# A change to a kernel

A Trainium2 kernel in raw Bass. Each change is traced through the code before it is run; then its result is given, and at the end why.

## The inputs

From the reference program:

~~~python
kernel_name = 'mk_seq_preln_d1_jaxref_r8_18ed53'
~~~

The reference program's inputs, by name, type and shape:

~~~text
L0_attn_x: float32 [4, 512, 128]
L0_attn_W_kqv: float32 [128, 384]
L0_attn_m: float32 [16, 1, 1]
L0_ffn_Wqkv: float32 [6, 128, 3072]
L0_ffn_q_scale: float32 [6, 64]
L0_ffn_k_scale: float32 [6, 64]
L0_ffn_Wo: float32 [6, 1024, 128]
L0_ffn_ln_g: float32 [6, 128]
L0_ffn_ln_b: float32 [6, 128]
L0_ffn_W1: float32 [6, 128, 682]
L0_ffn_b1: float32 [6, 682]
L0_ffn_W2: float32 [6, 341, 128]
L0_ffn_b2: float32 [6, 128]
~~~

## The kernel

This version passes the check below. Parts that the changes do not touch are left out, as marked.

~~~python
from contextlib import ExitStack
import numpy as np
import concourse.bass as bass
from concourse import mybir
F32 = mybir.dt.float32
F32R = mybir.dt.float32r
BF16 = mybir.dt.bfloat16
ALU = mybir.AluOpType
ACT = mybir.ActivationFunctionType
AX_X = mybir.AxisListType.X
P = 128
SEQS, TOK, D = 4, 512, 128
CHUNKS = TOK // P
HEADS = 16
GLOBAL_DIM = D // HEADS
GROUP = 4
# ... lines 17 to 24 left out
WINDOW = 32
QK_SCALE = 8.0
HALF_P = P // 2
REACH = HALF_P + WINDOW
NEAR = CHUNKS * REACH
TILES = 2 * CHUNKS
GPB = HEADS // GROUP
HALF_HEAD = DIM_HEAD // 2
FFN = int(D * 4 * 2 / 3)
FFN_TILES = [(j * P, min(P, FFN - j * P)) for j in range(-(-FFN // P))]
NF = len(FFN_TILES)
BODIES = DEPTH * SEQS
LN_EPS = 1e-5
MASKED = -1e30
NORM_SHIFT = 20
NORM_CAP = 1e12
LN_EXP = "natural_log_exp_and_others"
# ... lines 42 to 48 stand in the diff
    t = np.arange(TOK, dtype=np.float32)
    freqs = t[:, None] * inv_freq[None, :]
    freqs = np.concatenate([freqs, freqs], -1)
    base = ((half + np.float32(0.4 * DIM_HEAD)) / np.float32(1.4 * DIM_HEAD)).astype(np.float32)
    power = ((t - TOK // 2) / np.float32(WINDOW // 2)).astype(np.float32)
    scale = base[None, :] ** power[:, None]
    scale = np.concatenate([scale, scale], -1).astype(np.float32)
    inv = np.float32(1.0) / scale
    tables = [np.cos(freqs) * scale * np.float32(QK_SCALE), np.sin(freqs) * scale * np.float32(QK_SCALE),
              np.cos(freqs) * inv, np.sin(freqs) * inv]
    return np.stack([np.tile(x[:, 0:HALF_HEAD].T, (GROUP, 1)) for x in tables], 1).astype(np.float32)
def shape_constants():
    i = np.arange(P)[:, None]
    causal = np.where(np.arange(P)[None, :] <= i, 0.0, MASKED)
    here = np.arange(HALF_P)[:, None]
# ... lines 64 to 85 left out
    k_pos = ((row == 3 * n) | (row == 3 * n + 1))[:, None] * pos + (row == MAX_ROW)[:, None]
    q_m_hi, q_m_lo = (row == 3 * n), (row == 3 * n + 1)
    k_m_hi, k_m_lo = (row == 3 * n + 2), (row == 3 * n + 3)
    to_q = np.float32(float(D) ** -0.5)
    cols = np.stack([to_q * low_q, low_k, to_q * (real - 2 * low_q), real - 2 * low_k, q_m_hi, q_m_lo,
                     -1.0 * k_m_hi, -1.0 * k_m_lo,
                     np.full(P, LN_EPS), np.full(P, 2.0 ** -64), np.full(P, 0.5 * NORM_SHIFT * np.log(2.0)),
                     np.zeros(P)], 1).astype(np.float32)
    wide = np.concatenate([squares, q_pos, k_pos, cols], 1).astype(np.float32)
    return masks, blocks, np.ascontiguousarray(wide)
LOW_Q, LOW_K, SIGN_Q, SIGN_K, M_HI_Q, M_LO_Q, M_HI_K, M_LO_K, C_EPS, C_TINY, C_SHIFT, C_ZERO = range(12)
def build_program(nc, x, w_kqv, m, w_qkv, q_scale, k_scale, w_o, ln_g, ln_b, w_1, b_1, w_2, b_2,
                  rotary, masks, blocks, wide, out):
    with ExitStack() as ctx:
        def sb(name, shape, dt=F32):
# ... lines 101 to 107 stand in the diff
        mask_sb = sb("mask_sb", [P, 2 * HALF_P + 4 * NEAR + P], BF16)
        eye_half = mask_sb[:, 0:2 * HALF_P].rearrange("p (b n) -> p b n", b=2)
        near_first = mask_sb[:, 2 * HALF_P:2 * HALF_P + 2 * NEAR].rearrange("p (b n) -> p b n", b=2)
        near_mask = mask_sb[:, 2 * HALF_P + 2 * NEAR:2 * HALF_P + 4 * NEAR].rearrange("p (b n) -> p b n", b=2)
        eye16 = mask_sb[:, 2 * HALF_P + 4 * NEAR:2 * HALF_P + 4 * NEAR + P]
        blocks_sb = sb("blocks_sb", [P, 3, GROUP, P], BF16)
        eye_rows, causal_rows, causal_turned_rows = (blocks_sb[:, i, :, :] for i in range(3))
        ones16 = sb("ones16", [P, HALF_P], BF16)
        ones32 = sb("ones32", [P, SLOT])
        wide_sb = sb("wide_sb", [P, 3 * P + 2 * TOK + 12])
        eye, mean_w, head_ones = (wide_sb[:, i * P:(i + 1) * P] for i in range(3))
        q_pos = wide_sb[:, 3 * P:3 * P + TOK]
        k_pos = wide_sb[:, 3 * P + TOK:3 * P + 2 * TOK]
        def const(i, rows=P):
            return wide_sb[0:rows, 3 * P + 2 * TOK + i:3 * P + 2 * TOK + i + 1]
# ... lines 123 to 146 left out
        sq_sum = sb("sq_sum", [P, 2, TOK])
        ss_hi = sb("ss_hi", [P, TOK], F32R)
        ss_lo = sb("ss_lo", [P, TOK], F32R)
        ones_r = sb("ones_r", [P, P], F32R)
# ... lines 151 to 158 left out
        probs_t = sb("probs_t", [P, GROUP, NEAR])
# ... lines 160 to 168 left out
        mask_raw = by_cos[:].rearrange("p a b t -> p (a b t)")[:, 0:2 * HALF_P + 4 * NEAR + P]
# ... lines 170 to 184 left out
        part_hi = sq_sum[:, 0, :]
        scaled = sq_sum[:, 1, :]
# ... lines 187 to 194 left out
        row_max = probs_t[:].rearrange("p a b -> p (a b)")[:, 0:2 * TOK].rearrange("p (s c q) -> p s c q", s=2, c=CHUNKS)
        g_inv = sb("g_inv", [P, CHUNKS, GROUP])
        o_glob = r_norm[:, 1, :].rearrange("p (c d) -> p c d", c=CHUNKS)
        s_const = sem("const_loaded")
# ... lines 199 to 226 left out
        a_tn = sem("g_max_turned")
        a_qm = sem("g_max_in_rows")
        a_s2 = sem("g_scores_by_key")
        a_exp = sem("g_exp_ready")
        a_o = sem("g_attended_global")
        a_og = sem("g_group_out")
        a_ot = sem("g_group_turned")
        a_inv = sem("g_sums_inverted")
        a_oe = sem("g_heads_normed")
        a_x1 = sem("g_x_residual")
        a_yt = sem("g_y_turned")
        a_state = sem("g_state_ready")
        s_xin = sem("x_in_loaded")
        s_xs = sem("xs_ready")
        s_xhi = sem("xs_hi_written")
        s_p = [sem("q_proj"), sem("k_proj")]
        s_sq = [sem("q_squared"), sem("k_squared")]
        s_ss = [sem("q_squares_summed_and_parted"), sem("k_squares_summed")]
        s_lt = [sem("q_layer_tables"), sem("k_layer_tables")]
        s_tab = [sem("q_times_tables"), sem("k_times_tables")]
        s_rot = [sem("q_rotated"), sem("k_rotated")]
        s_n2 = [sem("q_norm2"), sem("k_norm2")]
        s_ln = [sem("q_ln"), sem("k_ln")]
        s_r = [sem("q_rnorm"), sem("k_rnorm")]
        s_fin = [sem("q_final"), sem("k_final")]
        s_v = sem("v_proj")
        s_ve = sem("v_out")
        s_s = sem("scores_for_max")
        s_mx = sem("max_ready")
        s_tm = sem("max_turned")
        s_nm = sem("max_row_ready")
        s_st = sem("turned_scores")
        s_e = sem("probs_ready")
        s_half = sem("attended_half")
        s_sums = sem("sums_attended")
# ... lines 262 to 287 left out
        O_BANK, TURN_BANK = bank[6], bank[7]
# ... lines 289 to 312 left out
        def ring_pair(phase, g, i):
            return ring[PLACE[phase, g, i] % 3]
        block = ctx.enter_context(nc.Block())
        @block.sync
        def _(sp):
            sp.dma_start(x_tok[:], x.rearrange("b (c p) d -> p (b c) d", p=P)).then_inc(s_x, 16)
            sp.dma_start(wide_sb[:], wide).then_inc(s_const, 16)
            sp.dma_start(mask_raw, masks).then_inc(s_const, 16)
            sp.dma_start(blocks_raw, blocks).then_inc(s_const, 16)
            sp.dma_start(wkqv_sb, w_kqv).then_inc(s_const, 16)
            sp.wait_ge(s_zero, 1)
            with nc.allow_non_contiguous_dma("sixteen numbers"):
                for r in range(3 * GLOBAL_DIM, 3 * GLOBAL_DIM + 4):
                    sp.dma_start(m_col[r:r + SLOT * (GROUP - 1) + 1:SLOT, :],
                                 m.rearrange("(g h) a b -> h (g a b)", g=GROUP)).then_inc(s_const, 16)
            sp.dma_start(rot_sb[:], rotary).then_inc(s_par, 16)
            def load_pair(l, pair):
                sp.dma_start(w_raw[:, pair % 2, :, :],
                             w_qkv[l, :, :].rearrange("d (t n) -> d t n", t=3)[:, :, pair * P:(pair + 1) * P]
                             ).then_inc(s_raw[pair % 2], 16)
            def load_wo(l):
                if not (isinstance(l, int) and l == 0):
# ... lines 335 to 339 left out
            def load_w1(l):
                if not (isinstance(l, int) and l == 0):
                    sp.wait_ge(s_w1s, l)
                sp.dma_start(w1_raw[:], w_1[l, :, :]).then_inc(s_w1, 16)
            def load_w2(l):
                if not (isinstance(l, int) and l == 0):
# ... lines 346 to 349 left out
            def load_input(g, s, ready=None):
                if not (isinstance(g, int) and g == 0):
# ... lines 352 to 357 left out
            def body(g, s, l_rest=None, l_w2=None, l_next=None, first=False, last=False):
# ... lines 359 to 362 left out
                elif not last:
# ... lines 364 to 377 left out
            for pair in range(PAIRS):
                if pair >= 2:
                    sp.wait_ge(s_w, pair - 1)
                load_pair(0, pair)
            with nc.allow_non_contiguous_dma("per-feature parameters, once"):
                for i, src in enumerate((q_scale, k_scale)):
                    cols = src.rearrange("l d -> d l")
                    for h in range(GROUP):
                        for half in range(2):
                            sp.dma_start(scales[h * SLOT:(h + 1) * SLOT, i, half, :],
                                         cols[half * HALF_HEAD:(half + 1) * HALF_HEAD, :]).then_inc(s_par, 16)
# ... lines 389 to 414 left out
        CONST_LOADS = 4 + 4
        @block.gpsimd
        def _(pool):
            pool.memset(m_col[:], 0.0).then_inc(s_zero, 1)
            def split_pair(l, pair):
                loads = 16 * (PAIRS // 2 * l + pair // 2 + 1)
                split = PAIRS * l + pair + 1
                pool.wait_ge(s_raw[pair % 2], loads)
                grp, at = divmod(pair, 2)
                at = slice(DIM_HEAD * at, DIM_HEAD * (at + 1))
                own = slice(pair * P, (pair + 1) * P)
                raw = w_raw[:, pair % 2, :, :]
# ... lines 427 to 433 left out
                for half in range(2):
                    pool.tensor_tensor(lo_half[:, :, half, :, :], raw_half[:, :, half, :, :],
                                       hi_half[:, :, half, :, :].bitcast(F32), ALU.subtract)
                pool.tensor_tensor(wv_lo[:, own], raw[:, V_W, :], wv_hi[:, own].bitcast(F32), ALU.subtract
                                   ).then_inc(s_w, 1)
            def sum_squares(n, i):
                pool.wait_ge(s_sq[i], n + 1)
                if not (isinstance(n, int) and n == 0):
                    pool.wait_ge(s_n2[i], n)
                pool.tensor_tensor(sq_sum[:, i, :], sq[:, i, 0, :], sq[:, i, 1, :], ALU.add).then_inc(s_ss[i], 1)
            def rotate(n, i, x):
                pool.wait_ge(s_tab[i], n + 1)
# ... lines 446 to 456 left out
            def shift_tokens(f):
                pool.wait_ge(f_mid, f + 1)
                if not (isinstance(f, int) and f == 0):
# ... lines 460 to 465 left out
            def split_w1(l):
                pool.wait_ge(s_w1, 16 * (l + 1))
                if isinstance(l, int) and l == 0:
# ... lines 469 to 473 left out
                pool.tensor_tensor(w1_lo[:], w1_raw[:], w1_hi[:].bitcast(F32), ALU.subtract).then_inc(s_w1s, 1)
            def body(g, age=2, l_next=None, last=False):
                for grp in range(GPB):
# ... lines 477 to 483 left out
                    if l_next is not None:
                        pool.wait_ge(s_p[1], n + 1)
                        pool.wait_ge(s_v, V_HALF * (2 * g + (1 if grp < GPB // 2 else 2)))
                        for pair in (2 * grp, 2 * grp + 1):
                            split_pair(l_next, pair)
                        if grp == 0:
                            pool.wait_ge(s_w, PAIRS * l_next + 2)
            pool.wait_ge(s_const, 16 * CONST_LOADS)
# ... lines 492 to 498 left out
            for pair in range(PAIRS):
                split_pair(0, pair)
# ... lines 501 to 516 left out
        def _(pe):
# ... lines 518 to 522 left out
            pe.wait_ge(s_const, 16 * CONST_LOADS)
            def ring_free(phase, g, i):
                at = PLACE[phase, g, i]
# ... lines 526 to 550 left out
            def project_group(g, k):
                s, grp = divmod(g, GROUP)
                turn_bank_free("qk", 2 * g + k)
                extra(EXTRA.get((g, k), 0))
# ... lines 555 to 560 left out
            def scores_by_query(g, i):
                c, pair = divmod(i, 2)
# ... lines 563 to 567 left out
                for j in range(2):
                    rows = slice(SLOT * (2 * pair + j), SLOT * (2 * pair + j + 1))
                    pe.matmul(dst[:, j, 0:n], qa[rows, g % GROUP, c * P:(c + 1) * P], ka[g % GROUP][rows, 0:n],
                              start=True, stop=False)
                for b in reversed(range(GROUP)):
                    for j in range(2):
                        rows = slice(SLOT * (2 * pair + j), SLOT * (2 * pair + j + 1))
# ... lines 575 to 583 left out
            def scores_by_key(g, i):
                c, pair = divmod(i, 2)
# ... lines 586 to 590 left out
                for j in range(2):
                    rows = slice(SLOT * (2 * pair + j), SLOT * (2 * pair + j + 1))
                    pe.matmul(dst[:, j, 0:n], ka[g % GROUP][rows, c * P:(c + 1) * P], qa[rows, g % GROUP, c * P:TOK],
                              start=True, stop=False)
                for b in range(GROUP):
                    for j in range(2):
                        rows = slice(SLOT * (2 * pair + j), SLOT * (2 * pair + j + 1))
# ... lines 598 to 666 left out
            def head_rows(r):
                return slice(SLOT * r, SLOT * (r + 1))
            def half(e):
                return slice(HALF_P * e, HALF_P * (e + 1))
            def q_bank_free(n, g, grp, age):
                if not (isinstance(n, int) and n == 0):
# ... lines 673 to 691 left out
            def max_banks_free(n, g, grp, age):
                if not (isinstance(n, int) and n == 0):
# ... lines 694 to 701 left out
            def keys_banks_free(n, g, grp, age, nxt):
                if grp == 0:
                    pe.wait_ge(s_ve, V_HALF * (2 * g + 1) + 1)
                if grp == 1:
                    pe.wait_ge(s_ve, V_HALF * (2 * g + 1) + 3)
                if grp == 2 and age > 1:
                    pe.wait_ge(f_he, NF * g - NF)
                if grp == 3 and nxt:
                    pe.wait_ge(s_ve, V_HALF * (2 * g + 2) + 2)
            def project(n, g, grp, i, parts=(0, 1)):
                if i == 0:
                    pe.wait_ge(s_w, PAIRS * (g // SEQS) + 2 * grp + 2)
                    if grp == 0:
                        pe.wait_ge(s_xs, g + 1)
                for x in parts:
                    mm = three(ring[2 + i][:, x, :], (wqk_hi[:, i, grp, x, :], wqk_lo[:, i, grp, x, :]), (xs_hi, xs_lo))
                if 1 in parts:
                    mm.then_inc(s_p[i], 1)
            def norm2_q(n):
                pe.wait_ge(s_tab[0], n + 1)
                pe.wait_ge(s_ss[0], Q_PARTS * n + 3)
                pe.matmul(bank[4], ones_r[:], ss_hi[:], start=True, stop=False)
                pe.matmul(bank[4], ones_r[:], ss_lo[:], start=False, stop=True).then_inc(s_n2[0], 1)
            def norm2_k(n):
                pe.wait_ge(s_tab[1], n + 1)
                pe.wait_ge(s_ss[1], n + 1)
                pe.matmul(bank[6], head_ones, sq_sum[:, 1, :], start=True, stop=True).then_inc(s_n2[1], 1)
            def value_tile(g, half_, c, b):
                if c == 0:
                    pe.wait_ge(s_w, PAIRS * (g // SEQS) + PAIRS // 2 * (half_ + 1))
                at = slice(half_ * INNER // 2, (half_ + 1) * INNER // 2)
                lhs = (xs_hi[:, c * P:(c + 1) * P], xs_lo[:, c * P:(c + 1) * P])
                three(bank[b], lhs, (wv_hi[:, at], wv_lo[:, at])).then_inc(s_v, 1)
            def upper_half(ap):
                return ap.bitcast(BF16)[:, 1::2]
            def max_scores(n):
                pe.wait_ge(s_fin[0], n + 1)
                pe.wait_ge(s_fin[1], n + 1)
                for b in range(2):
                    for e in range(2):
                        for r in range(GROUP):
                            pe.matmul(max_bank[r][half(e), 0:NEAR], eye_half[head_rows(r), b, :],
                                      (near_first, near_mask)[e][head_rows(r), b, :], start=(b == 0), stop=False)
                for c in range(CHUNKS):
                    for x in range(2):
# ... lines 747 to 754 left out
            def turn_max(n):
                pe.wait_ge(s_mx, 2 * n + 2)
                for c in range(CHUNKS):
                    mm = pe.matmul(bank[7][:, c * P:(c + 1) * P], neg_max[:, c, :], eye16, start=True, stop=True)
                mm.then_inc(s_tm, 1)
            def turned_scores(n, chunks):
                if chunks[0] == 0:
                    for b in range(2):
                        for e in range(2):
                            for r in range(GROUP):
                                pe.matmul(bank[r][half(e), 0:NEAR], eye_half[head_rows(r), b, :],
                                          near_mask[head_rows(r), b, :], start=(b == 0), stop=False)
                for c in chunks:
                    for x in range(2):
                        for e in range(2):
                            for r in range(GROUP):
                                at = HALF_P * (2 * c + e)
                                pe.matmul(bank[r][half(e), c * REACH:(c + 1) * REACH],
                                          k_fin[head_rows(r), x, WINDOW + at:WINDOW + at + HALF_P],
                                          q_fin[head_rows(r), x, at:at + REACH], start=False, stop=False)
            def take_maxima(n):
                pe.wait_ge(s_nm, n + 1)
                for e in range(2):
                    for r in range(GROUP):
                        row = slice(SLOT * r, SLOT * r + 1)
                        seen = neg_row[row, HALF_P * e:HALF_P * e + TOK].rearrange("p (c q) -> p c q", c=CHUNKS)
                        mm = pe.matmul(bank[r][half(e), 0:NEAR].rearrange("p (c q) -> p c q", c=CHUNKS),
                                       ones16[row, :], seen[:, :, 0:REACH], start=False, stop=True)
                mm.then_inc(s_st, 1)
            def attend_part(grp, x, e, dst, fresh):
                for i in range(CHUNKS):
                    tile = 2 * i + e
                    at = HALF_P * tile
                    q = min(REACH, TOK - at)
                    for r in range(GROUP):
                        head = GROUP * grp + r
                        first = head * DIM_HEAD + x * HALF_HEAD
                        w = ones32[half(e), :] if x == 2 else v_sb[half(e), i, first:first + HALF_HEAD]
                        yield (dst[head_rows(r), at:at + q], w, probs_t[half(e), r, i * REACH:i * REACH + q],
                               fresh and i == 0)
# ... lines 795 to 801 stand in the diff
                        pe.wait_ge(s_ve, V_HALF * (2 * g + 2))
                else:
                    pe.wait_ge(s_const, 16 * CONST_LOADS)
                    pe.wait_ge((s_half, s_sums)[phase - 1], n + 1)
                even, odd = ((2, 0), (1, 2), (0, 1))[phase]
# ... lines 807 to 812 stand in the diff
                            mm = pe.matmul(dst, w, p, start=start, stop=True, skip_group_check=True)
                mm.then_inc((s_half, s_sums, s_o)[phase], 1)
            def out_proj(f, half_, part):
                l = f // SEQS
                if half_ == 0 and part == 0:
                    pe.wait_ge(s_wo, 16 * 2 * GROUP * (l + 1))
                for a in (GPB * half_ + 2 * part, GPB * half_ + 2 * part + 1):
                    mm = pe.matmul(bank[(5, 7)[half_]], wo_sb[:, a, :], o_feat[:, a, :], start=(a % GPB == 0), stop=(a % GPB == GPB - 1))
                if part == 1:
                    mm.then_inc((f_wa, f_wb)[half_], 1)
            def mean(f):
                pe.wait_ge(f_sh, f + 1)
                pe.matmul(bank[5], mean_w, x_sh[:], start=True, stop=True).then_inc(f_mean, 1)
            def var(f):
                pe.wait_ge(f_sq, f + 1)
                pe.matmul(bank[5], mean_w, sq_f[:], start=True, stop=True).then_inc(f_var, 1)
            def up(f, i):
# ... lines 830 to 835 left out
                three(bank[(5, 3, 4, 7, 3, 6)[i]][0:n, :], (w1_hi[:, off:off + n], w1_lo[:, off:off + n]), (y_hi, y_lo)
                      ).then_inc(f_h, 1)
            def down(f, tiles):
# ... lines 839 to 842 left out
                for j in tiles:
                    n = FFN_TILES[j][1]
                    mm = pe.matmul(bank[5], w2_sb[0:n, j, :], gates[0:n, j, :], start=(j == 0), stop=(j == NF - 1))
                if tiles[-1] == NF - 1:
                    mm.then_inc(f_w2, 1)
            def body(g, age=2, last=False):
                f, old = g - 1, g - 2
                for grp in range(GPB):
                    n = GPB * g + grp
                    nxt = not (last and grp == GPB - 1)
# ... lines 853 to 855 left out
                    if nxt:
# ... lines 857 to 865 left out
                    if grp == 3 and nxt:
                        value_tile(g + 1, 0, 1, 6)
                    turn_max(n)
                    if not (isinstance(n, int) and n == 0):
                        pe.wait_ge(s_nrm, n)
                    turned_scores(n, (0, 1))
                    if nxt:
                        keys_banks_free(n, g, grp, age, nxt)
                        project(n + 1, gn, grp_n, 1, parts=(0,))
                        pe.wait_ge(s_nm, n + 1)
                        project(n + 1, gn, grp_n, 1, parts=(1,))
                    turned_scores(n, (2, 3))
                    take_maxima(n)
                    if nxt:
                        pe.wait_ge(s_tab[0], n + 2)
                    if grp == 0 and age > 1:
                        up(old, 0)
                    if grp == 1 and age > 0:
                        mean(f)
                    if grp == 2 and age > 0:
                        var(f)
                    if grp == 3 and nxt:
                        value_tile(g + 1, 0, 2, 5)
                    if nxt:
                        norm2_q(n + 1)
                    attend(n, g, grp, 0)
                    if grp == 0 and age > 1:
                        up(old, 1)
                    if nxt:
                        norm2_k(n + 1)
                    if grp == 0 and age > 0:
                        out_proj(f, 1, 0)
                    if grp == 1 and age > 1:
                        up(old, 3)
                    attend(n, g, grp, 1)
                    if grp == 0:
                        if age > 1:
                            pe.wait_ge(s_ln[0], n + 2)
                            up(old, 2)
                        if age > 0:
                            out_proj(f, 1, 1)
                    if grp == 1 and age > 1:
                        up(old, 4)
                    if grp == 2 and age > 1:
                        pe.wait_ge(f_ln, g)
                        down(old, range(NF))
                    if grp == 3 and nxt:
                        pe.wait_ge(s_ln[0], n + 2)
                        value_tile(g + 1, 0, 3, 4)
                    attend(n, g, grp, 2)
                    if grp == 0:
                        if age > 1:
                            pe.wait_ge(f_gelu, NF * g - NF - 2)
# ... lines 919 to 926 left out
                    if grp == 3:
                        if nxt:
# ... lines 929 to 936 left out
            norm2_k(0)
            pe.wait_ge(s_tab[0], 1)
# ... lines 939 to 975 left out
            for i in range(SEQS * CHUNKS // 4):
                if i >= 2:
                    pe.wait_ge(o_e, 4 * (i - 1))
                for c in range(4):
                    mm = pe.transpose(bank[i % 2][:, c * P:(c + 1) * P], state[:, (4 * i + c) * P:(4 * i + c + 1) * P],
# ... lines 981 to 983 left out
        def _(act):
            def rstd_of(what, s):
# ... lines 986 to 989 left out
                act.activation(rstd, rstd, ACT.Exp, scale=-0.5).then_inc(a_rstd, 1)
            def turned_x_out(s):
                act.wait_ge(a_xt, s + 1)
                act.activation(xn_t[s % 2][:], TURN_BANK[:], ACT.Copy).then_inc(a_xte, 1)
            def state_out(s):
                act.wait_ge(a_yt, s + 1)
                act.activation(state[:, s * TOK:(s + 1) * TOK], TURN_BANK[:], ACT.Copy).then_inc(a_state, 1)
            def values_out(s):
                act.wait_ge(a_v, s + 1)
                for c in range(CHUNKS):
                    one = act.activation(v_slots[s % 2][c].rearrange("p (h r) -> p h r", r=SLOT)[:, :, 0:GLOBAL_DIM],
                                         TURN_BANK[:, c * P:(c + 1) * P].rearrange("p (h d) -> p h d", d=GLOBAL_DIM),
                                         ACT.Copy)
# ... lines 1003 to 1011 left out
            def exps_global(g, i):
                c, pair = divmod(i, 2)
# ... lines 1014 to 1017 left out
                act.activation(pt_glob[(CHUNKS * g + c) % 3][:, 2 * pair:2 * pair + 2, 0:n],
                               ring_pair(2, g, i)[:, :, 0:n], ACT.Exp).then_inc(a_exp, 1)
            def group_out(g):
# ... lines 1021 to 1023 left out
                act.activation(o_group[:], O_BANK[:], ACT.Copy).then_inc(a_og, 1)
            act.preload_act_table_set(LN_EXP)
            act.wait_ge(s_const, 16 * CONST_LOADS)
# ... lines 1027 to 1051 left out
                    state_out(s - 1)
                for i in range(6, 8 if old else 6):
                    exps_global(g - 1, i)
                if grp == 0 and s + 1 < SEQS:
                    rstd_of("x", s + 1)
                if grp == 1 and s > 0:
                    rstd_of("y", s - 1)
            state_out(SEQS - 1)
            def layer_tables(l, i):
                if not (isinstance(l, int) and l == 0):
                    act.wait_ge(s_tab[i], GPB * SEQS * l)
                for part, x, factor in ((0, 0, 0), (0, 1, 1), (1, 0, 0), (1, 1, 2)):
                    one = act.activation(tabs[:, i, part, x, :], rot_sb[:, 2 * i + part, :], ACT.Identity,
                                         scale=scales[:, i, factor, bass.ds(l, 1)])
                one.then_inc(s_lt[i], 1)
            def square(n, i):
                act.wait_ge(s_p[i], n + 1)
                if not (isinstance(n, int) and n == 0):
                    act.wait_ge(s_ss[i], Q_PARTS * n if i == 0 else n)
                act.activation(sq[:, i, :, :], ring[2 + i][:], ACT.Square).then_inc(s_sq[i], 1)
            def upper_part(n):
                act.wait_ge(s_ss[0], Q_PARTS * n + 1)
                act.activation(ss_hi[:], sq_sum[:, 0, :], ACT.Copy).then_inc(s_ss[0], 1)
            def rnorm(n, i):
                act.wait_ge(s_n2[i], n + 1)
                if not (isinstance(n, int) and n == 0):
                    act.wait_ge(s_fin[i], n)
                act.activation(r_norm[:, i, :], bank[4 + 2 * i], ACT.Ln, bias=const(C_TINY),
                               scale=float(2 ** NORM_SHIFT)).then_inc(s_ln[i], 1)
                act.wait_ge(s_ln[i], n + 1)
                act.activation(r_norm[:, i, :], r_norm[:, i, :], ACT.Exp, bias=const(C_SHIFT), scale=-0.5
                               ).then_inc(s_r[i], 1)
            def value_out(g, half_, c, b):
                if c == 0 and half_ == 1 and not (isinstance(g, int) and g == 0):
                    act.wait_ge(s_o, GPB * g)
                if c == 0 and half_ == 0 and not (isinstance(g, int) and g == 0):
                    act.wait_ge(s_o, GPB * g - GPB // 2)
                act.wait_ge(s_v, V_HALF * (2 * g + half_) + c + 1)
                act.activation(v_sb[:, c, half_ * INNER // 2:(half_ + 1) * INNER // 2], bank[b], ACT.Copy
                               ).then_inc(s_ve, 1)
            def max_row(n):
                act.wait_ge(s_tm, n + 1)
                if not (isinstance(n, int) and n == 0):
                    act.wait_ge(s_st, n)
                act.activation(neg_row[:, 0:TOK], bank[7], ACT.Copy).then_inc(s_nm, 1)
            def exps(n):
# ... lines 1098 to 1106 stand in the diff
                    act.wait_ge(s_nrm, n)
                act.activation(inv_sums[:], bank[2], ACT.Ln).then_inc(s_lns, 1)
                act.wait_ge(s_lns, n + 1)
                act.activation(inv_sums[:], inv_sums[:], ACT.Exp, scale=-1.0).then_inc(s_sum, 1)
            def square_f(f):
                act.wait_ge(f_cen, f + 1)
                act.activation(sq_f[:], x_cen[:], ACT.Square).then_inc(f_sq, 1)
            def rstd_ffn(f):
                act.wait_ge(f_var, f + 1)
                act.activation(rstd_f, bank[5], ACT.Ln, bias=const(C_EPS)).then_inc(f_ln, 1)
                act.wait_ge(f_ln, f + 1)
                act.activation(rstd_f, rstd_f, ACT.Exp, scale=-0.5).then_inc(f_rstd, 1)
            def gelus(f):
                l = f // SEQS
                act.preload_act_table(ACT.Gelu)
                for i, b in ((0, 5), (1, 3), (2, 4)):
                    n = FFN_TILES[i][1]
                    act.wait_ge(f_h, 2 * NF * f + i + 1)
                    act.activation(gates[0:n, i, :], bank[b][0:n, :], ACT.Gelu, bias=b1_sb[0:n, i, bass.ds(l, 1)]
                                   ).then_inc(f_gelu, 1)
            def body(g, age=2, l_next=None, last=False):
                f, old = g - 1, g - 2
                for grp in range(GPB):
                    n = GPB * g + grp
                    nxt = not (last and grp == GPB - 1)
                    if nxt:
                        square(n + 1, 0)
                    if grp == 0:
                        value_out(g, 1, 0, 6)
                    if grp == 1:
                        value_out(g, 1, 2, 6)
                    if grp == 3 and nxt:
                        value_out(g + 1, 0, 1, 6)
                    max_row(n)
                    if nxt:
                        upper_part(n + 1)
                        square(n + 1, 1)
                    exps(n)
                    if nxt:
                        rnorm(n + 1, 0)
                    if grp == 2 and age > 0:
                        rstd_ffn(f)
                    if grp == 3 and nxt:
                        value_out(g + 1, 0, 2, 5)
                    if nxt:
                        rnorm(n + 1, 1)
                    invert_sums(n)
                    if grp == 0 and age > 1:
                        gelus(old)
                    if grp == 0:
                        value_out(g, 1, 1, 5)
                        if age > 1:
                            act.preload_act_table_set(LN_EXP)
                    if grp == 1 and age > 0:
                        square_f(f)
                    if grp == 1:
                        value_out(g, 1, 3, 4)
                    if grp == 2 and l_next is not None:
                        layer_tables(l_next, 0)
                    if grp == 2 and not last:
                        value_out(g + 1, 0, 0, 4)
                    if grp == 2 and l_next is not None:
                        layer_tables(l_next, 1)
                    if grp == 3 and nxt:
                        value_out(g + 1, 0, 3, 4)
            act.wait_ge(v0, 23)
            for i in range(2):
                layer_tables(0, i)
            for i in range(2):
                square(0, i)
            upper_part(0)
            for i in range(2):
                rnorm(0, i)
            for c, b in enumerate((5, 4, 0, 1)):
                value_out(0, 0, c, b)
            def layer(l, first=False, last=False):
                body(SEQS * l, age=0 if first else 2)
                body(SEQS * l + 1, age=1 if first else 2)
                body(SEQS * l + 2)
                body(SEQS * l + SEQS - 1, l_next=None if last else l + 1, last=last)
            layer(0, first=True)
            with act.Fori(1, DEPTH - 1) as l:
                layer(l)
            layer(DEPTH - 1, last=True)
            gelus(BODIES - 2)
            act.preload_act_table_set(LN_EXP)
            square_f(BODIES - 1)
            rstd_ffn(BODIES - 1)
            gelus(BODIES - 1)
        @block.vector
        def _(dve):
# ... lines 1198 to 1203 left out
            dve.wait_ge(s_const, 16 * CONST_LOADS)
            dve.wait_ge(v0, 4)
            dve.tensor_copy(blocks_sb[:].rearrange("p a b c -> p (a b c)"), blocks_raw)
            dve.tensor_copy(ones_r[:], head_ones)
# ... lines 1208 to 1215 left out
            dve.tensor_tensor(m_lo, m_col[:], m_round[:].bitcast(F32), ALU.subtract).then_inc(v0, 1)
# ... lines 1217 to 1250 left out
            def normalise(what, s):
# ... lines 1252 to 1256 left out
                for c in range(CHUNKS):
                    one = dve.tensor_scalar(x_nrm[:, c, :], x_tok[:, s * CHUNKS + c, :],
                                            mean_var[:, c, 0:1], rstd[:, c:c + 1], ALU.subtract, ALU.mult)
                one.then_inc(a_xn, 1)
            def query_max(g, i):
                c, pair = divmod(i, 2)
                dve.wait_ge(a_s1, STEPS * g + i + 1)
                at = 2 * pair * SLOT + MAX_ROW
# ... lines 1265 to 1270 left out
            def heads_out(g):
                grp = g % GROUP
                heads = slice(grp * GROUP, (grp + 1) * GROUP)
# ... lines 1274 to 1315 left out
            dve.wait_ge(a_state, SEQS)
            HALF = D // 2
            dve.memset(x_in[HALF:P, 0:1], 0.0).then_inc(v0, 1)
            dve.memset(x_sh[HALF:P, 0:1], 0.0).then_inc(v0, 1)
            dve.memset(q_fin[:, :, TOK:], 0.0).then_inc(v0, 1)
            dve.memset(k_fin[:, :, 0:WINDOW], 0.0).then_inc(v0, 1)
            dve.tensor_scalar(scales[:, :, 2, :], scales[:, :, 1, :], -1.0, None, ALU.mult).then_inc(v0, 1)
            dve.wait_ge(v0, 23)
            dve.memset(scratch[:, 0:1], 0.0).then_inc(f_x, 1)
            def times_tables(n, l, i):
                dve.wait_ge(s_sq[i], n + 1)
                if l is not None:
                    dve.wait_ge(s_lt[i], l + 1)
                if not (isinstance(n, int) and n == 0):
                    dve.wait_ge(s_rot[i], n)
                    dve.wait_ge(s_fin[i], n)
                dve.tensor_tensor(by_cos[:, i, :, :], ring[2 + i][:], tabs[:, i, 0, :, :], ALU.mult)
                dve.tensor_tensor(by_sin[:, i, :, :], ring[2 + i][:], tabs[:, i, 1, :, :], ALU.mult).then_inc(s_tab[i], 1)
            def lower_part(n):
                dve.wait_ge(s_ss[0], Q_PARTS * n + 2)
                dve.tensor_tensor(ss_lo[:], sq_sum[:, 0, :], ss_hi[:].bitcast(F32), ALU.subtract).then_inc(s_ss[0], 1)
            def final(n, i):
                dve.wait_ge(s_r[i], n + 1)
                dve.wait_ge(s_rot[i], n + 1)
                if not (isinstance(n, int) and n == 0):
                    dve.wait_ge(s_st, n)
                dst = (q_fin[:, :, 0:TOK], k_fin[:, :, WINDOW:])[i]
                dve.scalar_tensor_tensor(out=dst, in0=r_norm[:, i, :].unsqueeze(1).to_broadcast([P, 2, TOK]),
                                         scalar=NORM_CAP, in1=rotated[:, i, :, :],
                                         op0=ALU.min, op1=ALU.mult).then_inc(s_fin[i], 1)
            def maxima(n):
                if not (isinstance(n, int) and n == 0):
                    dve.wait_ge(s_tm, n)
                dve.wait_ge(s_s, n + 1)
                for pair in range(2):
                    at = 2 * pair * SLOT
                    dve.tensor_reduce(neg_max[:, :, at:at + SLOT + 1:SLOT].rearrange("p c h -> p h c"),
                                      max_ring[pair][:, :, 0:NEAR].rearrange("p h (c k) -> p h c k", c=CHUNKS),
                                      AX_X, ALU.max, negate=True).then_inc(s_mx, 1)
            def shifted_input(g):
# ... lines 1356 to 1358 left out
                dve.tensor_tensor(xs_lo, x_in[:], xs_hi.bitcast(F32), ALU.subtract).then_inc(s_xs, 1)
            def normalise_out(n, grp):
                dve.wait_ge(s_sum, n + 1)
                dve.wait_ge(s_o, n + 1)
                dve.tensor_tensor(o_feat[:, 2 * grp:2 * grp + 2, :], ring[0][:],
                                  inv_sums[:].unsqueeze(1).to_broadcast([P, 2, TOK]), ALU.mult).then_inc(s_nrm, 1)
            def first_half(g):
                at = (g % SEQS) * TOK
                dve.wait_ge(f_wa, g + 1)
                dve.tensor_tensor(state[:, bass.ds(at, TOK)], bank[5], state[:, bass.ds(at, TOK)], ALU.add
                                  ).then_inc(f_part, 1)
            def mid(f):
# ... lines 1371 to 1373 left out
                dve.tensor_tensor(state[:, bass.ds(at, TOK)], bank[7], state[:, bass.ds(at, TOK)], ALU.add
                                  ).then_inc(f_mid, 1)
            def centre(f):
                dve.wait_ge(f_mean, f + 1)
                dve.tensor_tensor(x_cen[:], x_sh[:], bank[5], ALU.subtract).then_inc(f_cen, 1)
            def norm_ffn(f):
# ... lines 1380 to 1387 left out
                dve.scalar_tensor_tensor(out=y_lo, in0=y_f[:], scalar=shift, in1=y_hi.bitcast(F32),
                                         op0=ALU.add, op1=ALU.subtract).then_inc(f_ylo, 1)
            def value(f, j):
# ... lines 1391 to 1394 left out
                dve.scalar_tensor_tensor(out=gates[0:n, j, :], in0=bank[(7, 3, 6)[j]][0:n, :],
                                         scalar=b1_sb[0:n, NF + j, bass.ds(l, 1)], in1=gates[0:n, j, :],
                                         op0=ALU.add, op1=ALU.mult).then_inc(f_he, 1)
            def residual(f):
                l = f // SEQS
                at = (f % SEQS) * TOK
                dve.wait_ge(f_w2, f + 1)
                dve.wait_ge(f_mid, f + 1)
                dve.scalar_tensor_tensor(out=state[:, bass.ds(at, TOK)], in0=bank[5],
                                         scalar=vecs[:, 2, bass.ds(l, 1)], in1=state[:, bass.ds(at, TOK)],
                                         op0=ALU.add, op1=ALU.add).then_inc(f_x, 1)
            def body(g, age=2, last=False):
                f, old = g - 1, g - 2
                for grp in range(GPB):
                    n = GPB * g + grp
                    nxt = not (last and grp == GPB - 1)
                    l = None if grp + 1 < GPB else (g + 1) // SEQS
                    maxima(n)
                    if grp == 2 and age > 1:
                        value(old, 2)
                    if nxt:
                        times_tables(n + 1, l, 0)
                        lower_part(n + 1)
                        times_tables(n + 1, l, 1)
                    if grp == 2 and not last:
                        dve.wait_ge(s_p[1], GPB * (g + 1))
                        dve.wait_ge(s_v, V_HALF * (2 * g + 2))
                        shifted_input(g + 1)
                    if grp == 1 and age > 0:
                        centre(f)
                    if nxt:
                        final(n + 1, 0)
                    if grp == 1 and age > 1:
                        value(old, 0)
                    if grp == 3 and age > 0:
                        norm_ffn(f)
                    if nxt:
                        final(n + 1, 1)
                    if grp == 0 and age > 0:
                        mid(f)
                    if grp == 1 and age > 1:
                        value(old, 1)
                    if grp == 2 and age > 1:
                        residual(old)
                    normalise_out(n, grp)
                    if grp == 3:
                        first_half(g)
            shifted_input(0)
            times_tables(0, 0, 0)
            lower_part(0)
            times_tables(0, 0, 1)
            for i in range(2):
                final(0, i)
            body(0, age=0)
            body(1, age=1)
            with dve.Fori(2, BODIES - 1) as g:
                body(g)
            body(BODIES - 1, last=True)
            f = BODIES - 1
            mid(f)
            centre(f)
            for j in range(NF):
                value(f - 1, j)
            residual(f - 1)
            norm_ffn(f)
            for j in range(NF):
                value(f, j)
            residual(f)
            for i in range(SEQS * CHUNKS):
                dve.wait_ge(o_t, i // 4 + 1)
                dve.tensor_tensor(x_tok[:, i, :], x_tok[:, i, :], bank[(i // 4) % 2][:, (i % 4) * P:(i % 4 + 1) * P],
# ... lines 1466 to 1483 left out
~~~

## The check

Each version is built for the chip and then run in the instruction-level simulator with its race detector on. The run must end, and the outputs must be finite and agree with the reference within bounds. A version can fail by a data race, a semaphore race, a deadlock, NaN or inf, wrong values, a read of memory that it has not written, or a refusal by the build. The simulator fills memory that was never written with NaN and refuses most reads of bytes that still belong to an earlier tile. The race detector takes semaphore waits and drains, with what follows from them, as order. Queue order serves between TensorE's matmuls and transposes, except in the row-tile case below; on another engine it does not order a compute instruction's write after an earlier compute instruction's read, whatever the distance. It also counts as data races, when nothing orders them, two engines on one PSUM bank and 32-partition quadrant, reads included; two matmuls from different row tiles of one tiling mode into one bank and quadrant; and two Pool instructions in which different Q7 cores both read or both write the same 16 partitions, the cores being counted from each operand's start partition. A wait on an engine's compute instruction covers its earlier compute instructions. Most reads of SBUF or PSUM bytes last written under another tensor's name are refused, padding included.

## Change 1, to the kernel above

~~~diff
--- before.py
+++ after.py
@@ -42,7 +42,7 @@
 V_HALF = CHUNKS
 Q_PARTS = 3
 V_W = 2
-EXTRA = {(2, 0): 79, (2, 1): 1, (3, 0): 1, (3, 1): 1, (4, 0): 1, (4, 1): 1, (5, 0): 1, (5, 1): 1, (6, 0): 1, (6, 1): 1, (7, 0): 1, (7, 1): 1, (8, 0): 1, (8, 1): 1, (9, 0): 1, (9, 1): 1, (10, 0): 1, (10, 1): 1, (11, 0): 1, (11, 1): 1, (12, 0): 1, (12, 1): 1, (13, 0): 1, (13, 1): 1, (14, 0): 1, (14, 1): 1, (15, 0): 1, (15, 1): 1}
+EXTRA = {(2, 0): 77, (2, 1): 1, (3, 0): 1, (3, 1): 1, (4, 0): 1, (4, 1): 1, (5, 0): 1, (5, 1): 1, (6, 0): 1, (6, 1): 1, (7, 0): 1, (7, 1): 1, (8, 0): 1, (8, 1): 1, (9, 0): 1, (9, 1): 1, (10, 0): 1, (10, 1): 1, (11, 0): 1, (11, 1): 1, (12, 0): 1, (12, 1): 1, (13, 0): 1, (13, 1): 1, (14, 0): 1, (14, 1): 1, (15, 0): 1, (15, 1): 1}
 def rotary_constants():
     half = np.arange(0, DIM_HEAD, 2, dtype=np.float32)
     inv_freq = (1.0 / np.float32(10000.0) ** (half / DIM_HEAD)).astype(np.float32)
@@ -101,7 +101,8 @@
             return ctx.enter_context(nc.sbuf_tensor(name, shape, dt))
         def sem(name):
             return ctx.enter_context(nc.semaphore(name))
-        ring = [ctx.enter_context(nc.psum_tensor(f"ring{i}", [P, 2, 512], F32)) for i in range(4)]
+        psum = ctx.enter_context(nc.psum_tensor("ring", [P, 8, 512], F32))
+        ring = [psum[:, 2 * i:2 * i + 2, :] for i in range(4)]
         bank = [ring[i // 2][:, i % 2, :] for i in range(8)]
         max_ring = [ring[3], ring[1]]
         max_bank = [max_ring[r // 2][:, r % 2, :] for r in range(GROUP)]
@@ -795,7 +796,7 @@
             def attend(n, g, grp, phase):
                 if phase == 0:
                     pe.wait_ge(s_const, 16 * CONST_LOADS)
-                    pe.wait_ge(s_e, 2 * n + 2)
+                    pe.wait_ge(s_e, 2 * n + 1)
                     if grp == 0:
                         pe.wait_ge(s_ve, V_HALF * (2 * g + 1))
                     if grp == 2:
@@ -807,6 +808,9 @@
                 fresh = ((True, True), (True, False), (False, False))[phase]
                 steps = list(zip(attend_part(grp, even, 0, bank[even], fresh[0]), attend_part(grp, odd, 1, bank[odd], fresh[1])))
                 for at in range(0, len(steps), GROUP):
+                    if phase == 0 and at == len(steps) // 2:
+                        pe.wait_ge(s_const, 16 * CONST_LOADS)
+                        pe.wait_ge(s_e, 2 * n + 2)
                     for side in range(2):
                         for step in steps[at:at + GROUP]:
                             dst, w, p, start = step[side]
@@ -1098,9 +1102,9 @@
                 act.wait_ge(s_st, n + 1)
                 if not (isinstance(n, int) and n == 0):
                     act.wait_ge(s_o, n)
-                for pair in range(2):
-                    act.activation(probs_t[:, 2 * pair:2 * pair + 2, :], ring[pair][:, :, 0:NEAR], ACT.Exp
-                                   ).then_inc(s_e, 1)
+                for part in range(2):
+                    cols = slice(part * NEAR // 2, (part + 1) * NEAR // 2)
+                    act.activation(probs_t[:, :, cols], psum[:, 0:GROUP, cols], ACT.Exp).then_inc(s_e, 1)
             def invert_sums(n):
                 act.wait_ge(s_sums, n + 1)
                 if not (isinstance(n, int) and n == 0):
~~~

### Trace

**Step 1. The hunks in order.**
- `EXTRA[(2, 0)]` goes from 79 to 77. It is an argument of `extra(...)` in `project_group`, whose body is left out.
- The four PSUM tensors `ring0..3` of `[P, 2, 512]` become one tensor `ring` of `[P, 8, 512]`, and `ring[i]` becomes an access pattern over banks 2i and 2i+1.
- `attend` phase 0 now waits for `s_e >= 2n+1` instead of `2n+2`.
- Inside the step loop of phase 0, at `at == len(steps) // 2`, the wait for `2n+2` is added.
- `exps` used to be split by bank pair (0-1, then 2-3). It is now split by columns: `psum[:, 0:GROUP, cols]` into `probs_t[:, :, cols]`, with cols 0:192 then 192:384, each incrementing `s_e` by 1.

**Step 2. The EXTRA count.** The printed lines show only `extra(EXTRA.get((g, k), 0))`. The body of `extra` lies in lines 526 to 550, left out. No printed semaphore count depends on 79. The verdict cannot rest on this hunk.

**Step 3. One PSUM tensor.** The size is 8 × 512 × 4 = 16384 bytes per partition, exactly the 16 KiB of PSUM. Earlier it was 4 × 4096, the same total. `ring[i // 2][:, i % 2, :]` gives bank i: for i=5, `psum[:, 4:6, :]` indexed at 1 is bank 5. `max_ring = [ring[3], ring[1]]` gives banks 6, 7 and 2, 3, as before. Uses such as `ring[2 + i][:]` index an access pattern with `[:]`, which `TURN_BANK[:]` already does on one. Bytes do not change place, provided the single tensor starts at bank 0, which it must because it fills the whole space. This hunk closes.

**Step 4. The operand of the new Exp.** `psum[:, 0:4, 0:192]` is 128 partitions, four rows 512 fp32 apart, 192 elements each: 768 elements, partition in dim 0. The Trainium skill's "Advanced Engine Details and Errata" allows one instruction to read several PSUM banks. The output `probs_t[:, :, cols]` is `[P, 4, 192]`, so the shapes match. Slice r of `psum[:, 0:4]` is bank r, and `take_maxima` finishes head r's scores in `bank[r]`. `probs_t[:, r, :]` therefore gets the same values as before. The two parts cover 0:384 = NEAR with no gap.

**Step 5. Are the probabilities present when read?** `attend_part` yields 4 chunks × 4 heads = 16 steps, and the zip has 16. `at` runs 0, 4, 8, 12, and the middle is 8. At 0 (i=0) the columns read are 0:96, and at 4 (i=1) they are 96:192, all within part 0. At 8 (i=2) they are 192:288, and at 12 (i=3) 288:288+q, where q = 96 for tile 6 (at=384, 512-384=128) and 64 for tile 7. Both are in part 1, behind the added wait. The semaphore: before body n, `s_e` is 2n; part 0 makes 2n+1 and part 1 makes 2n+2. For n=0 these are 1 and 2, for n=5 they are 11 and 12, and for the last n=B they are 2B+1 and 2B+2. The two increments come from one engine in order, so `probs_t` reads are sound.

**Step 6. What do the early steps write, and who still reads there?** For phase 0, `even, odd = (2, 0)`, so the destinations are `bank[even]` = bank 2 and `bank[odd]` = bank 0. Part 1 of the Exp reads `psum[:, 0:4, 192:384]`: banks 0, 1, 2 and 3 on all 128 partitions. The old wait at `2n+2` stood before every write to banks 0 and 2. The new one lets the 16 matmuls of `at` 0 and 4 through once part 0 alone has completed.

By hand for n=0:
- `at=0` writes bank 2, columns 0:96 (e=0, at=0), and bank 0, columns 64:160 (e=1, at=64).
- `at=4`, i=1: tile 2 gives at=128, q=96, bank 2, columns 128:224. Tile 3 gives at=192, bank 0, columns 192:288.

Head rows r=0..3 cover all four quadrants. So columns 192:224 of bank 2 and 192:288 of bank 0 hold scores that part 1 has yet to read, and they may be replaced by partial sums. Besides the bytes, the bank and quadrant coincide for every one of these writes, even those at columns below 192.

**Step 7. Does another wait on PE cover part 1 of the Exp?** On ACT the order in body n is `square(n+1, 0)`, perhaps `value_out`, `max_row(n)`, `upper_part(n+1)`, `square(n+1, 1)`, `exps(n)`, `rnorm(n+1, 0)`. On PE between `take_maxima(n)` and `attend(n, g, grp, 0)`:
- `s_tab[0] >= n+2` comes from `times_tables(n+1, l, 0)`, which needs `s_sq[0]`, incremented before `exps`.
- `norm2_q(n+1)` needs `s_ss[0] >= 3(n+1)+3`, from `lower_part`, which follows `upper_part`, also before `exps`.
- `s_ve >= 4(2g+1)` at grp 0 and `4(2g+2)` at grp 2 count value copies from earlier groups.

For n=0, age=0, there is no `up`, `mean` or `var` in between. Nothing there waits on anything ACT does after part 0. The first ACT increments after part 1 are on `s_e` itself (2) and `s_ln[0]`, which PE awaits only after phase 1 in some groups. `norm2_k(n+1)` comes after phase 0. No left-out line stands inside `attend` or between these calls for grp 0.

**Step 8. Could hardware order save it?** ACT and PE are separate engines, and part 1 is issued after part 0 without any wait, so it is just running when `s_e` reaches 2n+1. The Trainium skill's "PSUM — Partial Sum Buffer" states that a TensorE write and a ScalarE read on one bank × quadrant at once is a collision error, and that disjoint columns do not help. The stated race detector counts exactly that. The old split would have left banks 2 and 3 to its second half; the new one has all four open.

**Step 9. Remaining places.** `exps(n+1)` overwriting `probs_t` waits for `s_o >= n+1`, after all attend phases. Phases 1 and 2 wait for `s_half` and `s_sums`, incremented after phase 0 has passed the `2n+2` wait, so bank 1 is safe. No cycle arises: part 1 waits only for what part 0 waited for.

**Step 10. Weighing.** The shape, semaphore and tensor changes hold. The early phase 0 matmuls into banks 2 and 0 are unordered with the second Exp reading those banks, from n=0 on every trip. Wrong values might also follow from overwritten scores, but the unordered pair exists on every schedule and is reported first. The forecast is a data race on PSUM.

Verdict before the run: it fails with a data race (chance of passing: 3 in 100).

### Result

The version failed with a data race.

~~~text
PsumBankConflict: PSUM bank conflict (core 0): PE WRITE(ring) and the earlier Activation READ(ring) both use PSUM bank 2, partitions 0-31, and nothing orders them: the earlier instruction is Activation instruction #274 and engine PE is only synchronized with Activation instructions through #273.
Prior Instruction I-11291 : ACT Activation out=[dt.float32@probs_t_set+192:[[1536, 128], [384, 4], [1, 192]]] in=[dt.float32@ring_set+192:[[4096, 128], [512, 4], [1, 192]], 0, 1, 0] func=ActivationFunctionType.Exp  update:S[probs_ready]++1
Current Instruction I-5477 :  PE Matmult wait:S[v_out]>=4 out=[dt.float32@ring_set+1024:[[4096, 32], [1, 96]]] in=[dt.float32@probs_t_set:[[1536, 64], [1, 96]], dt.float32@ones32_set:[[32, 64], [1, 32]]] start_tensor_calc=True stop_tensor_calc=True tile_size=(64, 32) tile_position=(0, 0) 
~~~

## Trying a fix

Step 6 of the trace found this: the message's Activation #274 is the Exp on columns 192:384, reading bank 2, and the PE write at `ring_set+1024` is the first step of phase 0. A repair must free banks 0 and 2 with the first increment of `s_e`.

~~~diff
--- before.py
+++ after.py
@@ -808,4 +808,6 @@
                 fresh = ((True, True), (True, False), (False, False))[phase]
                 steps = list(zip(attend_part(grp, even, 0, bank[even], fresh[0]), attend_part(grp, odd, 1, bank[odd], fresh[1])))
+                if phase == 0:
+                    steps = [steps[GROUP * i + r] for part in range(2) for i in range(CHUNKS) for r in (part, part + 2)]
                 for at in range(0, len(steps), GROUP):
                     if phase == 0 and at == len(steps) // 2:
@@ -1104,6 +1106,5 @@
                     act.wait_ge(s_o, n)
                 for part in range(2):
-                    cols = slice(part * NEAR // 2, (part + 1) * NEAR // 2)
-                    act.activation(probs_t[:, :, cols], psum[:, 0:GROUP, cols], ACT.Exp).then_inc(s_e, 1)
+                    act.activation(probs_t[:, part:GROUP:2, :], psum[:, part:GROUP:2, 0:NEAR], ACT.Exp).then_inc(s_e, 1)
             def invert_sums(n):
                 act.wait_ge(s_sums, n + 1)
~~~

The first Exp now reads banks 0 and 2 and makes heads 0 and 2; the eight steps before the inner wait use only those heads and write only those banks. The second Exp reads banks 1 and 3. Within each bank, each quadrant keeps its order of matmuls, so `start` and the sums stay the same. The counts stay 2n+1 and 2n+2. The risks are the stepped patterns, if overlap is judged by their span, and a left-out wait that relied on the old split by pairs. Chance of passing: 87 in 100.

The patched version passed the check.

The run confirms that the bank conflict is gone with the early start kept; the patched version was not run on a chip. The patch cures the fault, since the second Exp no longer reads the banks that phase 0 writes, and 16 matmuls still precede the inner wait. It gives up the split by columns. "A repair must free banks 0 and 2 with the first increment" is too strong: a wait for `2 * n + 2` before the first matmul would also order both Exps, without that overlap. No run tested `EXTRA` alone.

## Why change 1 failed

The deciding rule is the bank and quadrant rule, in the message and in the Trainium skill's "PSUM — Partial Sum Buffer". There a TensorE write meeting a ScalarE read gives an error and wrong read data, so a chip is exposed too (not run). Before the change, the wait for `2 * n + 2` ahead of the first phase 0 matmul ordered both Exps before every write.

The trace in hindsight. Step 6 decided it: destinations banks 2 and 0 set against a second Exp that reads banks 0 to 3. Step 7 closed the escape by looking for another PE wait that covers that Exp; its claim is firm for group 0 with `age=0`, while the `up` calls of later bodies have left-out lines. Step 2 rested on the left-out body of `extra`. The patched version keeps 77 and the single PSUM tensor and passes, so neither makes it fail, but no run shows what 77 in place of 79 does. The overwritten scores were the second fault named. The patched version does not have it, since the first Exp has read banks 0 and 2 in full before a matmul writes them.

To carry over. When a read of PSUM is split into parts and a wait that guards later matmuls is lowered to the first part, list the banks and quadrants that the remaining parts still read and compare them with those the released matmuls write, because disjoint columns of one bank and quadrant still conflict.
